# A change to a kernel

A Trainium2 kernel in Tile for eight cores. Each change is traced through the code before it is run; then its result is given, and at the end why.

## The inputs

From the reference program:

~~~python
kernel_name = 'mk_sandwich_d1_jaxref_r4_f4a655'
~~~

The reference program's inputs, by name, type and shape, before any split over the cores:

~~~text
L0_attn_x: bfloat16 [4, 1024, 256]
L0_attn_norm_w: bfloat16 [256]
L0_attn_in_proj_w: bfloat16 [256, 1024]
L0_attn_conv_w: bfloat16 [512, 1, 4]
L0_attn_dt_w: bfloat16 [512, 512]
L0_attn_dt_b: bfloat16 [512]
L0_attn_A_log: bfloat16 [512, 16]
L0_attn_B_w: bfloat16 [512, 16]
L0_attn_C_w: bfloat16 [512, 16]
L0_attn_D_skip: bfloat16 [512]
L0_attn_out_proj_w: bfloat16 [512, 256]
L0_ffn_gate_w: bfloat16 [256, 8]
L0_ffn_Wg: bfloat16 [8, 256, 704]
L0_ffn_Wu: bfloat16 [8, 256, 704]
L0_ffn_Wd: bfloat16 [8, 704, 256]
L0_ffn_Sg: bfloat16 [256, 352]
L0_ffn_Su: bfloat16 [256, 352]
L0_ffn_Sd: bfloat16 [352, 256]
~~~

## The kernel

This version passes the check below.

~~~python
import contextlib
import concourse.bass as bass
import concourse.tile as tile
from concourse import mybir
from concourse.libnrt import (
    PhysicalAddress,
    TRN2_NUM_CORES_PER_NODE,
    get_dma_mask_from_physical,
    logical_to_physical_core_id,
)
from concourse.kernels.custom_comms.operand import DstId, remote_transfer
from concourse.masks import make_identity, make_upper_triangular
F32, F16, BF = mybir.dt.float32, mybir.dt.float16, mybir.dt.bfloat16
ACT = mybir.ActivationFunctionType
OP = mybir.AluOpType
GROUPS = [list(range(8))]
ET = mybir.EngineType
T, D, DI, NS, NE, IM, ISH = 1024, 256, 512, 16, 8, 704, 352
TM = 256
NCH = 4
HC = 128
CAP = 192
NOSLOT = 1000.0
def input_shard_spec():
    return {
        "L0_attn_x": (("core_a", "core_b"), None, None),
        "L0_attn_dt_w": (None, "hbm"),
        "L0_attn_dt_b": ("hbm",),
        "L0_attn_A_log": ("hbm", None),
        "L0_attn_D_skip": ("hbm",),
    }
def core_at(arm, rank):
    base = arm.logical - arm.logical % 8
    return logical_to_physical_core_id((base + rank) % TRN2_NUM_CORES_PER_NODE, arm.node_id_4, trn_type="TRN2")
def kernel(tc, ins, outs):
    nc = tc.nc
    V, S, G, P, Y = nc.vector, nc.scalar, nc.gpsimd, nc.tensor, nc.sync
    I = {k.replace("L0_attn_", "").replace("L0_ffn_", ""): v for k, v in ins.items()}
    out = outs[0]
    pid = Y.partition_id()
    hh = Y.snap(pid % 2)
    own = Y.snap(hh * 256)
    oth = Y.snap(256 - hh * 256)
    es = contextlib.ExitStack()
    with es:
        es.enter_context(tc.manual_schedule(engines={ET.Activation, ET.DVE, ET.PE, ET.Pool, ET.SP}))
        cst = es.enter_context(tc.sbuf_pool(name="cst", bufs=1))
        big = es.enter_context(tc.sbuf_pool(name="big", bufs=1))
        st = es.enter_context(tc.sbuf_pool(name="st", bufs=4))
        dr = es.enter_context(tc.tile_pool(name="dr", bufs=1, space=bass.MemoryType.DRAM))
        pre_stack = contextlib.ExitStack()
        pre = pre_stack.enter_context(tc.sbuf_pool(name="pre", bufs=1))
        xin = pre.tile([128, 8, D], BF, name="xin")
        xsrc = I["x"][0, :, :].rearrange("(n p) d -> p n d", p=128)
        win = pre.tile([128, 2, 1024], BF, name="win")
        wsrc = I["in_proj_w"][:, :].rearrange("(k p) m -> p k m", p=128)
        cw = pre.tile([128, 4, 4], BF, name="cw")
        csrc = I["conv_w"][:, 0, :]
        wdt = pre.tile([128, 4, 256], BF, name="wdt")
        wbc = pre.tile([128, 4, 32], BF, name="wbc")
        wo = cst.tile([128, 4, 256], BF, name="wo")
        alog = pre.tile([128, 2, 16], BF, name="alog")
        S.dma_start(out=xin[:, 0:4, :], in_=xsrc[:, 0:4, :])
        S.dma_start(out=alog[:], in_=I["A_log"][:, :].rearrange("(k p) s -> p k s", p=128))
        HALF = ((0, own), (1, oth))
        for j, o in HALF:
            Y.dma_start(out=win[:, :, 512 + j * 256:512 + (j + 1) * 256], in_=wsrc[:, :, bass.ds(o + 512, 256)])
            Y.dma_start(out=win[:, :, j * 256:(j + 1) * 256], in_=wsrc[:, :, bass.ds(o, 256)])
            Y.dma_start(out=cw[:, 2 * j:2 * j + 2, :], in_=csrc[bass.ds(o, 256), :].rearrange("(k p) c -> p k c", p=128))
        nw = pre.tile([128, 2], BF, name="nw")
        S.dma_start(out=nw[:], in_=I["norm_w"][:].rearrange("(k p) -> p k", p=128))
        S.dma_start(out=xin[:, 4:8, :], in_=xsrc[:, 4:8, :])
        for j, o in HALF:
            sl = slice(2 * j, 2 * j + 2)
            Y.dma_start(out=wbc[:, sl, 0:16], in_=I["B_w"][bass.ds(o, 256), :].rearrange("(k p) c -> p k c", p=128))
            Y.dma_start(out=wbc[:, sl, 16:32], in_=I["C_w"][bass.ds(o, 256), :].rearrange("(k p) c -> p k c", p=128))
            Y.dma_start(out=wdt[:, sl, :], in_=I["dt_w"][bass.ds(o, 256), :].rearrange("(k p) c -> p k c", p=128))
        dtb = pre.tile([1, 256], BF, name="dtb")
        Y.dma_start(out=dtb[:], in_=I["dt_b"][:].rearrange("(o f) -> o f", o=1))
        dsk = pre.tile([128, 2], BF, name="dsk")
        Y.dma_start(out=dsk[:], in_=I["D_skip"][:].rearrange("(k p) -> p k", p=128))
        ident = cst.tile([128, 128], F16, name="ident")
        make_identity(nc, ident[:])
        nhalf = cst.tile([128, 8], F32, name="nhalf")
        G.memset(nhalf[:], -0.5)
        cwf = pre.tile([128, 4, 4], F32, name="cwf")
        cdg = pre.tile([128, 4, 4, 128], F16, name="cdg")
        dskf = pre.tile([128, 2], F32, name="dskf")
        ddg = pre.tile([128, 2, 128], F16, name="ddg")
        nwf = pre.tile([128, 2], F32, name="nwf")
        Aexp = pre.tile([128, 2, 16], F16, name="Aexp")
        adg = pre.tile([128, 2, NS, 128], F16, name="adg")
        wgs = big.tile([128, NE - 1, 2, IM], BF, name="wg")
        wus = big.tile([128, NE - 1, 2, IM], BF, name="wu")
        wg = [wgs[:, e] for e in range(NE - 1)]
        wu = [wus[:, e] for e in range(NE - 1)]
        sg = big.tile([128, 2, ISH], BF, name="sg")
        su = big.tile([128, 2, ISH], BF, name="su")
        sd = big.tile([128, 3, 256], BF, name="sd")
        gw = cst.tile([128, 2, 8], BF, name="gw")
        xo = cst.tile([128, NCH, D], BF, name="xo")
        def load_weights(part):
            if part == 0:
                for j, o in HALF:
                    Y.dma_start(out=wo[:, 2 * j:2 * j + 2, :], in_=I["out_proj_w"][bass.ds(o, 256), :].rearrange("(k p) c -> p k c", p=128))
                Y.dma_start(out=gw[:], in_=I["gate_w"][:, :].rearrange("(k p) e -> p k e", p=128))
                Y.dma_start(out=xo[:], in_=I["x"][0, :, :].rearrange("(c hf p) d -> hf p c d", hf=2, p=128)[bass.ds(hh, 1), :, :, :].rearrange("o p c d -> (o p) c d"))
                Y.dma_start(out=sg[:, :, 0:ISH], in_=I["Sg"][:, :].rearrange("(k p) i -> p k i", p=128))
                Y.dma_start(out=su[:, :, 0:ISH], in_=I["Su"][:, :].rearrange("(k p) i -> p k i", p=128))
                Y.dma_start(out=sd[:, 0:2, :], in_=I["Sd"][0:256, :].rearrange("(k p) d -> p k d", p=128))
                Y.dma_start(out=sd[0:96, 2, :], in_=I["Sd"][256:352, :])
            for e in range(2 * part, min(2 * part + 2, NE - 1)):
                Y.dma_start(out=wg[e], in_=I["Wg"][e].rearrange("(k p) i -> p k i", p=128))
                Y.dma_start(out=wu[e], in_=I["Wu"][e].rearrange("(k p) i -> p k i", p=128))
        ybuf = big.tile([128, 2, NCH, 2, HC], F16, name="ybuf")
        yrecv = big.tile([128, NCH, 2, HC], F16, name="yrecv")
        yown = big.tile([128, NCH, 2, HC], F16, name="yown")
        zT = big.tile([128, 2, 512], F16, name="zT")
        x1 = big.tile([128, NCH, D], F32, name="x1")
        zt = big.tile([128, NCH, D], F16, name="zt")
        mask = big.tile([128, NCH, 8], F16, name="mask")
        comb = big.tile([128, NCH, 8], F16, name="comb")
        posm = big.tile([128, NCH, 8], F16, name="posm")
        flag = big.tile([128, 1], mybir.dt.int32, name="flag")
        iota = cst.tile([128, CAP], F16, name="iota")
        G.iota(iota[:], pattern=[[1, CAP]], base=0, channel_multiplier=0, allow_small_or_imprecise_dtypes=True)
        upper = cst.tile([128, 128], F16, name="upper")
        make_upper_triangular(nc, upper[:], diag=False)
        ones = cst.tile([128, 128], F16, name="ones")
        G.memset(ones[:], 1.0)
        fin = big.tile([128, NCH, D], BF, name="fin")
        hv = V.snap(V.partition_id() % 2)
        def rstd_of(var_ap, eps, n, tag, mul=1.0):
            r = st.tile([128, n], F32, name=tag + str(n))
            V.tensor_scalar(out=r[:], in0=var_ap, scalar1=mul, scalar2=eps, op0=OP.mult, op1=OP.add)
            G.tensor_tensor(out=r[:], in0=r[:], in1=nhalf[:, 0:n], op=OP.pow)
            return r
        def stats(srcs, tag):
            n = len(srcs)
            mv = st.tile([128, n, 2], F32, name=f"mv{tag}{n}")
            s6 = st.tile([128, n, 6], F32, name=f"s6{tag}{n}")
            for i, s in enumerate(srcs):
                V.bn_stats(out=s6[:, i, :], in_=s)
            for i in range(n):
                V.bn_aggr(out=mv[:, i, :], in_=s6[:, i, :])
            return mv
        def neg_mean_r(mv, r, n, tag):
            m = st.tile([128, n], F32, name=f"nm{tag}{n}")
            V.scalar_tensor_tensor(out=m[:], in0=mv[:, :, 0], scalar=-1.0, in1=r[:], op0=OP.mult, op1=OP.mult)
            return m
        def pair_exchange(c0, c1, name):
            dst = yrecv[:, c0:c1].rearrange("p c j t -> p (c j t)")
            with tc.collective(replica_groups=GROUPS, shared_outs=[dst], sems=1, stream=name) as tcc:
                for arm in tc.SwitchCoreId([ET.Pool], n=4 * TRN2_NUM_CORES_PER_NODE):
                    rank = arm.logical % 8
                    ph = core_at(arm, rank ^ 1)
                    pa = PhysicalAddress.from_phys(ph)
                    mask = get_dma_mask_from_physical(arm.pa.phys, ph)
                    src = ybuf[:, (rank ^ 1) % 2, c0:c1].rearrange("p c j t -> p (c j t)")
                    tcc.remote_dma_fused([remote_transfer(dst_ids=[DstId(rid=pa.rid, pnc=pa.pnc)], dma_engine_mask=mask,
                                                          remote_sem=tcc.sems[0].sem, src=src, dst=dst)])
                    tcc.wait_inc(tcc.sems[0], bin(mask).count("1"), acquire=[dst])
            w = (c1 - c0) * 256
            V.tensor_copy(out=yown[:, c0:c1].rearrange("p c j t -> p (c j t)"),
                          in_=ybuf[:].rearrange("p q c j t -> p (q c j t)")[:, bass.ds(hv * 1024 + c0 * 256, w)])
        scan_psum = contextlib.ExitStack()
        pm = scan_psum.enter_context(tc.psum_pool(name="pms", bufs=2))
        pt = scan_psum.enter_context(tc.psum_pool(name="pt", bufs=3))
        py = scan_psum.enter_context(tc.psum_pool(name="py", bufs=1))
        def gate1(cs):
            ps = []
            for i, c in enumerate(cs):
                ptile = pm.tile([128, D], F32, name="px" if i % 2 else "pg")
                for k in range(4):
                    src = yown if k < 2 else yrecv
                    P.matmul(ptile[:], lhsT=src[:, c, k % 2, :], rhs=wo[:, k, :], start=(k == 0), stop=(k == 3))
                ps.append(ptile)
            n = len(cs)
            mv = stats([p[:] for p in ps], "o")
            r = rstd_of(mv[:, :, 1], 1e-5, n, "ro")
            if n > 1:
                nm = neg_mean_r(mv, r, n, "o")
            for i, c in enumerate(cs):
                if n > 1:
                    S.activation(out=x1[:, c, :], in_=ps[i][:], func=ACT.Identity, scale=r[:, i:i + 1], bias=nm[:, i:i + 1])
                else:
                    V.tensor_scalar(out=x1[:, c, :], in0=ps[i][:], scalar1=mv[:, i, 0:1], scalar2=r[:, i:i + 1], op0=OP.subtract, op1=OP.mult)
        def gate1b(cs):
            n = len(cs)
            V.tensor_tensor(out=x1[:, cs[0]:cs[0] + n, :], in0=x1[:, cs[0]:cs[0] + n, :], in1=xo[:, cs[0]:cs[0] + n, :], op=OP.add)
            mv = stats([x1[:, c, :] for c in cs], "z")
            r = rstd_of(mv[:, :, 1], 1e-5, n, "rz")
            return mv, r
        def gate2a(cs, mv, r):
            n = len(cs)
            pl = pm.tile([128, n, 8], F32, name="px")
            if n > 1:
                nm = neg_mean_r(mv, r, n, "z")
            for i, c in enumerate(cs):
                if n > 1:
                    S.activation(out=zt[:, c, :], in_=x1[:, c, :], func=ACT.Identity, scale=r[:, i:i + 1], bias=nm[:, i:i + 1])
                else:
                    V.tensor_scalar(out=zt[:, c, :], in0=x1[:, c, :], scalar1=mv[:, i, 0:1], scalar2=r[:, i:i + 1], op0=OP.subtract, op1=OP.mult)
                pz = pt.tile([128, 2, 128], F16, name="ptr")
                for k in range(2):
                    P.transpose(pz[:, k, :], zt[:, c, k * 128:(k + 1) * 128], ident[:])
                if n > 1:
                    S.activation(out=zT[:, :, c * 128:(c + 1) * 128], in_=pz[:], func=ACT.Copy)
                else:
                    V.tensor_copy(out=zT[:, :, c * 128:(c + 1) * 128], in_=pz[:])
                for k in range(2):
                    P.matmul(pl[:, i, :], lhsT=zT[:, k, c * 128:(c + 1) * 128], rhs=gw[:, k, :], start=(k == 0), stop=(k == 1))
            return pl
        def gate2b(cs, pl):
            n = len(cs)
            c0 = cs[0]
            sl = slice(c0, c0 + n)
            m8 = st.tile([128, n, 8], F32, name=f"m8{n}")
            for i in range(n):
                V.max(out=m8[:, i, :], in_=pl[:, i, :])
            V.tensor_tensor(out=mask[:, sl, :], in0=pl[:], in1=m8[:, :, 1:2].broadcast_to([128, n, 8]), op=OP.is_ge)
            lg = st.tile([128, n, 8], F32, name=f"lg{n}")
            V.tensor_tensor(out=lg[:], in0=pl[:], in1=m8[:, :, 0:1].broadcast_to([128, n, 8]), op=OP.subtract)
            pp = pm.tile([128, n, 8], F32, name="pg")
            for i, c in enumerate(cs):
                P.matmul(pp[:, i, :], lhsT=upper[:], rhs=mask[:, c, :], start=True, stop=(c == 0))
                for q in range(c):
                    P.matmul(pp[:, i, :], lhsT=ones[:], rhs=mask[:, q, :], start=False, stop=(q == c - 1))
            S.activation(out=lg[:], in_=lg[:], func=ACT.Exp)
            m2 = st.tile([128, n, 8], F32, name=f"m2{n}")
            V.tensor_scalar(out=m2[:], in0=mask[:, sl, :], scalar1=-NOSLOT, scalar2=NOSLOT, op0=OP.mult, op1=OP.add)
            V.tensor_tensor(out=posm[:, sl, :], in0=pp[:], in1=m2[:], op=OP.add)
            V.tensor_tensor(out=lg[:], in0=lg[:], in1=mask[:, sl, :], op=OP.mult)
            den = st.tile([128, n, 1], F32, name=f"den{n}")
            V.tensor_reduce(out=den[:], in_=lg[:], axis=mybir.AxisListType.X, op=OP.add)
            V.reciprocal(out=den[:], in_=den[:])
            V.tensor_tensor(out=comb[:, sl, :], in0=lg[:], in1=den[:].broadcast_to([128, n, 8]), op=OP.mult)
        def overflow_flag():
            pn = pm.tile([128, 8], F32, name="pg")
            for q in range(NCH):
                P.matmul(pn[:], lhsT=ones[:], rhs=mask[:, q, :], start=(q == 0), stop=(q == NCH - 1))
            mx = st.tile([128, 1], F32, name="mx")
            V.tensor_reduce(out=mx[:], in_=pn[:], axis=mybir.AxisListType.X, op=OP.max)
            V.tensor_scalar(out=flag[:], in0=mx[:], scalar1=CAP + 0.5, scalar2=None, op0=OP.is_gt)
        with tc.sbuf_pool(name="ph", bufs=1) as ph, tc.sbuf_pool(name="wk1", bufs=2) as wk, tc.sbuf_pool(name="w3", bufs=3) as w3, tc.sbuf_pool(name="wb", bufs=1) as wb:
            xnT = ph.tile([128, 2, T], F16, name="xnT")
            xi = ph.tile([128, 4, 4 + T], F16, name="xi")
            V.memset(xi[:, :, 0:4], 0.0)
            xc = ph.tile([128, 4, NCH, TM], F16, name="xc")
            dts = ph.tile([128, 2, NCH, 3, HC], F16, name="dts")
            us = ph.tile([128, 2, NCH, 2, HC], F16, name="us")
            ucb = {}
            ones16 = ph.tile([16, 128], F32, name="ones16")
            V.memset(ones16[:], 1.0)
            ones1 = ph.tile([1, TM], BF, name="ones1")
            V.memset(ones1[:], 1.0)
            bcd = dr.tile([NCH, 32, TM], F16, name="bcd")
            bbs, cbs, abs_, bus, hls = {}, {}, {}, {}, {}
            def norm_tiles(lo, hi):
                mv = stats([xin[:, t, :] for t in range(lo, hi)], f"p{lo}")
                r2 = rstd_of(mv[:, :, 1], 1e-11, hi - lo, "rp", mul=1.0 + 1e-6)
                return mv, r2
            def xn_part(lo, base, mv, r2):
                ptr = pt.tile([128, 2, 256], F16, name="ptr")
                for t in range(lo, lo + 2):
                    xn = wk.tile([128, D], F16, name="xn")
                    V.tensor_scalar(out=xn[:], in0=xin[:, t, :], scalar1=mv[:, t - base, 0:1], scalar2=r2[:, t - base:t - base + 1], op0=OP.subtract, op1=OP.mult)
                    for k in range(2):
                        P.transpose(ptr[:, k, (t - lo) * 128:(t - lo + 1) * 128], xn[:, k * 128:(k + 1) * 128], ident[:])
                return lo, ptr
            def xn_copy(part, eng):
                lo, ptr = part
                for k in range(2):
                    dst = xnT[:, k, lo * 128:lo * 128 + 256]
                    if eng is S:
                        S.activation(out=dst, in_=ptr[:, k, :], func=ACT.Copy, scale=nwf[:, k:k + 1])
                    else:
                        V.tensor_scalar(out=dst, in0=ptr[:, k, :], scalar1=nwf[:, k:k + 1], scalar2=None, op0=OP.mult)
            def gate(j, t0, n, name, dst):
                pg = (pt if name == "ptr" else pm).tile([128, n], F32, name=name)
                for k in range(2):
                    P.matmul(pg[:], lhsT=win[:, k, 512 + j * 128:512 + (j + 1) * 128], rhs=xnT[:, k, t0:t0 + n], start=(k == 0), stop=(k == 1))
                S.activation(out=dst, in_=pg[:], func=ACT.Silu)
            def inner(j, t0, n, name, src):
                px = pm.tile([128, n], F32, name=name)
                for k in range(2):
                    P.matmul(px[:], lhsT=win[:, k, j * 128:(j + 1) * 128], rhs=xnT[:, k, t0:t0 + n], start=(k == 0), stop=(k == 1))
                V.tensor_tensor(out=xi[:, j, 4 + t0:4 + t0 + n], in0=src, in1=px[:], op=OP.mult)
            def conv(c, j, name):
                t0 = c * TM
                pc = pm.tile([128, TM], F32, name=name)
                for k in range(4):
                    P.matmul(pc[:], lhsT=cdg[:, j, k, :], rhs=xi[:, j, t0 + 1 + k:t0 + 1 + k + TM], start=(k == 0), stop=(k == 3))
                S.activation(out=xc[:, j, c, :].rearrange("p (r k) -> p r k", r=2), in_=pc[:].rearrange("p (k r) -> p r k", r=2), func=ACT.Copy)
            prs, pcs = {}, {}
            def bcproj(c, names):
                pb = pm.tile([32, TM], F32, name=names[0])
                for k in range(4):
                    P.matmul(pb[:], lhsT=wbc[:, k, :], rhs=xc[:, k, c, :], start=(k == 0), stop=(k == 3))
                bc = wk.tile([32, TM], F16, name="bc")
                S.activation(out=bc[:], in_=pb[:], func=ACT.Copy)
                Y.dma_start(out=bcd[c], in_=bc[:])
                pc = pm.tile([16, HC], F32, name=names[1])
                for k in range(4):
                    P.matmul(pc[:], lhsT=wbc[:, k, 16:32], rhs=xc[:, k, c, 0:HC], start=(k == 0), stop=(k == 3))
                ce = wk.tile([16, HC], F32, name="ce")
                S.activation(out=ce[:], in_=pc[:], func=ACT.Copy)
                prs[c] = bc, ce
            def bcast(c):
                bbs[c] = wb.tile([128, NS, TM], F16, name="bb")
                cbs[c] = wk.tile([128, NS, TM], F16, name="cb")
                step = 8 if c == 0 else 16
                for s0 in range(0, 16, step):
                    Y.dma_start(out=bbs[c][:, s0:s0 + step, :], in_=bcd[c, s0:s0 + step, :].partition_broadcast(128))
                Y.dma_start(out=cbs[c][:], in_=bcd[c, 16:32, :].partition_broadcast(128))
            pds = {}
            def dt_mm(c, j, name):
                pd = pm.tile([128, TM], F32, name=name)
                for k in range(4):
                    P.matmul(pd[:], lhsT=wdt[:, k, j * 128:(j + 1) * 128], rhs=xc[:, k, c, :], start=(k == 0), stop=False)
                P.matmul(pd[:], lhsT=dtb[0:1, j * 128:(j + 1) * 128], rhs=ones1[:], start=False, stop=True)
                sp = wk.tile([128, TM], F32, name="sp")
                pds[c, j] = pd, sp
                S.activation(out=sp[:], in_=pd[:], func=ACT.Abs)
            def dt_log(c, j):
                pd, sp = pds[c, j]
                S.activation(out=sp[:], in_=sp[:], func=ACT.Exp, scale=-1.0)
                S.activation(out=sp[:], in_=sp[:], func=ACT.Ln, bias=1.0)
            def dt_max(c, j):
                pd, sp = pds[c, j]
                V.scalar_tensor_tensor(out=dts[:, j, c, 0:2, :].rearrange("p r k -> p (r k)"), in0=pd[:], scalar=0.0, in1=sp[:], op0=OP.max, op1=OP.add)
                V.tensor_tensor(out=dts[:, j, c, 2, :], in0=dts[:, j, c, 0, :], in1=dts[:, j, c, 1, :], op=OP.add)
            def u_mul(c, j):
                V.tensor_tensor(out=us[:, j, c].rearrange("p r k -> p (r k)"), in0=dts[:, j, c, 0:2, :].rearrange("p r k -> p (r k)"), in1=xc[:, j, c, :], op=OP.mult)
            def u_cb(c, name):
                bc, ce = prs[c]
                pr = wk.tile([16, HC], F32, name="pr")
                V.tensor_tensor(out=pr[:], in0=bc[0:16, 0:HC], in1=ce[:], op=OP.mult)
                pcb = pm.tile([128, HC], F32, name=name)
                P.matmul(pcb[:], lhsT=ones16[:], rhs=pr[:], start=True, stop=True)
                ucb[c] = wk.tile([128, 2, HC], F16, name="ucb")
                V.tensor_tensor(out=ucb[c][:], in0=us[:, :, c, 0, :], in1=pcb[:].unsqueeze(1).broadcast_to([128, 2, HC]), op=OP.mult)
            def exps(u, s0, s1):
                i, j = u // 2, u % 2
                if s0 == 0:
                    abs_[u] = w3.tile([128, 3, NS, HC], F16, name="ab")
                for s in range(s0, s1):
                    pe = pt.tile([128, 3, HC], F32, name="ptr")
                    P.matmul(pe[:].rearrange("p r k -> p (r k)"), lhsT=adg[:, j, s, :], rhs=dts[:, j, i].rearrange("p r k -> p (r k)"), start=True, stop=True)
                    S.activation(out=abs_[u][:, :, s, :], in_=pe[:], func=ACT.Exp, scale=-1.0)
            def bmul(u, s0=0, s1=NS):
                i, j = u // 2, u % 2
                if s0 == 0:
                    bus[u] = wb.tile([128, 2, NS, HC], F16, name="bu")
                for r in range(2):
                    V.tensor_tensor(out=bus[u][:, r, s0:s1, :], in0=us[:, j, i, r, :].unsqueeze(1).broadcast_to([128, s1 - s0, HC]), in1=bbs[i][:, s0:s1, r * HC:(r + 1) * HC], op=OP.mult)
            def tmul(u, s0=0, s1=NS):
                V.tensor_tensor(out=bus[u][:, 0, s0:s1, :], in0=bus[u][:, 0, s0:s1, :], in1=abs_[u][:, 1, s0:s1, :], op=OP.mult)
            def first(u, s0=0, s1=NS):
                if u >= 2:
                    if s0 == 0:
                        hls[u, "p"] = wk.tile([128, NS, 1], F16, name="hp")
                    V.tensor_tensor(out=hls[u, "p"][:, s0:s1, :], in0=abs_[u][:, 2, s0:s1, 0:1], in1=hls[u - 2][:, s0:s1, :], op=OP.mult)
                V.memset(abs_[u][:, 2, s0:s1, 0:1], 0.0)
            pbs = {}
            def bb(u, q):
                px = pm.tile([128, 4, HC], F32, name="px")
                pf = px[:].rearrange("p s k -> p (s k)")
                ss = slice(4 * q, 4 * q + 4)
                P.matmul(pf, lhsT=ident[:], rhs=bus[u][:, 1, ss, :].rearrange("p s k -> p (s k)"), start=True, stop=False)
                if u >= 2:
                    P.matmul(px[:, :, 0:1], lhsT=ident[:], rhs=hls[u, "p"][:, ss, :], start=False, stop=False)
                P.matmul(pf, lhsT=ident[:], rhs=bus[u][:, 0, ss, :].rearrange("p s k -> p (s k)"), start=False, stop=True)
                pbs[u, q] = pf
            def scan(u, q):
                ap = abs_[u][:, 2, 4 * q:4 * q + 4, :].rearrange("p s k -> p (s k)")
                V.tensor_tensor_scan(out=ap, data0=ap, data1=pbs[u, q], initial=0.0, op0=OP.mult, op1=OP.add)
                if q == 3 and u < 2 * NCH - 2:
                    hls[u] = wk.tile([128, NS, 1], F16, name=f"hl{u % 2}")
                    V.tensor_copy(out=hls[u][:], in_=abs_[u][:, 2, :, HC - 1:HC])
            def gmul(u, eng, s0=0, s1=NS):
                eng.tensor_tensor(out=abs_[u][:, 0, s0:s1, :], in0=abs_[u][:, 0, s0:s1, :], in1=cbs[u // 2][:, s0:s1, 0:HC], op=OP.mult)
            def ceven(u, eng, s0=0, s1=NS):
                a = abs_[u]
                if u < 2:
                    eng.memset(a[:, 0, s0:s1, 0:1], 0.0)
                else:
                    eng.tensor_tensor(out=a[:, 0, s0:s1, 0:1], in0=a[:, 0, s0:s1, 0:1], in1=hls[u - 2][:, s0:s1, :], op=OP.mult)
                eng.tensor_tensor(out=a[:, 0, s0:s1, 1:HC], in0=a[:, 0, s0:s1, 1:HC], in1=a[:, 2, s0:s1, 0:HC - 1], op=OP.mult)
            def codd(u, s0=0, s1=NS):
                V.tensor_tensor(out=abs_[u][:, 1, s0:s1, :], in0=abs_[u][:, 2, s0:s1, :], in1=cbs[u // 2][:, s0:s1, HC:TM], op=OP.mult)
            def ysum_parts(u):
                c, j = u // 2, u % 2
                pyt = []
                def head():
                    pyt.append(py.tile([128, TM], F32, name="py0"))
                    P.matmul(pyt[0][:], lhsT=ddg[:, j, :], rhs=xc[:, j, c, :], start=True, stop=False)
                    P.matmul(pyt[0][:, 0:HC], lhsT=ident[:], rhs=ucb[c][:, j, :], start=False, stop=False)
                def part(s0):
                    for s in range(s0, s0 + 4):
                        P.matmul(pyt[0][:].rearrange("p (r k) -> p r k", r=2), lhsT=ident[:], rhs=abs_[u][:, 0:2, s, :], start=False, stop=(s == NS - 1))
                def tail():
                    for q in range(2):
                        S.activation(out=ybuf[:, q, c, j, :].rearrange("p (k r) -> p r k", r=2), in_=pyt[0][:].rearrange("p (r q k) -> p q r k", r=2, q=2)[:, q], func=ACT.Copy)
                return [head] + [lambda s0=s0: part(s0) for s0 in range(0, NS, 4)] + [tail]
            def run(steps):
                for f in steps:
                    f()
            def weave(u, others, begin=0, per=1):
                k = 0
                for s in range(begin, NS):
                    exps(u, s, s + 1)
                    if s > begin + 1:
                        for f in others[k:k + per]:
                            f()
                        k += per
                run(others[k:])
            for q in range(14):
                warm = pm.tile([128, 512], F32, name="px")
                P.matmul(warm[:], lhsT=ident[:], rhs=ident[:].unsqueeze(1).broadcast_to([128, 4, 128]), start=True, stop=True)
            NLE = "natural_log_exp_and_others"
            mv0, r0 = norm_tiles(0, 4)
            S.preload_act_table_set(NLE)
            S.activation(out=Aexp[:], in_=alog[:], func=ACT.Exp)
            junk = st.tile([128, 8], F32, name="junk")
            S.activation(out=junk[:], in_=nhalf[:], func=ACT.Silu)
            V.tensor_copy(out=nwf[:], in_=nw[:])
            def junk_mm(n):
                for q in range(n):
                    warm = pm.tile([128, 512], F32, name="px")
                    P.matmul(warm[:], lhsT=ident[:], rhs=ident[:].unsqueeze(1).broadcast_to([128, 4, 128]), start=True, stop=True)
            sA = zt
            sB = [zT[:, 0, :], zT[:, 1, :]] + [yown[:].rearrange("p c j t -> p (c j t)")[:, q * 512:(q + 1) * 512] for q in range(2)]
            xn_copy(xn_part(0, 0, mv0, r0), S)
            xp = xn_part(2, 0, mv0, r0)
            junk_mm(3)
            V.tensor_copy(out=cwf[:], in_=cw[:])
            for j in range(4):
                if j < 2:
                    for k in range(4):
                        V.tensor_scalar(out=cdg[:, j, k, :], in0=ident[:], scalar1=cwf[:, j, k:k + 1], scalar2=None, op0=OP.mult)
                else:
                    G.tensor_tensor(out=cdg[:, j], in0=ident[:].unsqueeze(1).broadcast_to([128, 4, 128]), in1=cwf[:, j, :].unsqueeze(2).broadcast_to([128, 4, 128]), op=OP.mult)
            xn_copy(xp, V)
            sgs = [wk.tile([128, TM], F16, name=f"sg{j % 2}") for j in range(4)]
            for j in range(4):
                gate(j, 0, TM, "pg", sgs[j][:])
                inner(j, 0, TM, "px", sgs[j][:])
            for j in range(4):
                gate(j, 256, 256, "ptr", sA[:, j, :])
            mv1, r1 = norm_tiles(4, 8)
            for j in range(2):
                for q in range(2):
                    G.tensor_tensor(out=adg[:, j, q * 8:q * 8 + 8], in0=ident[:].unsqueeze(1).broadcast_to([128, 8, 128]),
                                    in1=Aexp[:, j, q * 8:q * 8 + 8].unsqueeze(2).broadcast_to([128, 8, 128]), op=OP.mult)
            for j in range(4):
                conv(0, j, "px" if j % 2 else "pg")
            bcproj(0, ("pg", "px"))
            bcast(0)
            S.preload_act_table_set(NLE)
            xp = xn_part(4, 4, mv1, r1)
            dt_mm(0, 0, "pg")
            dt_log(0, 0)
            dt_mm(0, 1, "px")
            xn_copy(xp, V)
            xp = xn_part(6, 4, mv1, r1)
            dt_max(0, 0)
            u_mul(0, 0)
            xn_copy(xp, V)
            load_weights(0)
            load_weights(1)
            exps(0, 0, 3)
            dt_log(0, 1)
            for j in range(4):
                inner(j, 256, 256, "pg", sA[:, j, :])
            def chain(q):
                bmul(0, 4 * q, 4 * q + 4)
                tmul(0, 4 * q, 4 * q + 4)
                first(0, 4 * q, 4 * q + 4)
            def cd_steps(c):
                steps = [lambda j=j: conv(c, j, "pg") for j in range(4)]
                return steps + [lambda: bcproj(c, ("pg", "pg")), lambda: dt_mm(c, 0, "pg"), lambda: dt_mm(c, 1, "pg"), lambda: dt_log(c, 0), lambda: dt_log(c, 1), lambda: bcast(c)]
            def cd_end(c):
                for j in range(2):
                    dt_max(c, j)
                    u_mul(c, j)
                u_cb(c, "pg")
            def mix(a, b):
                for k in range(max(len(a), len(b))):
                    run(a[k:k + 1] + b[k:k + 1])
            def decays(u, s0, s1):
                return [lambda s=s: exps(u, s, s + 1) for s in range(s0, s1)]
            exps(0, 3, 8)
            chain(0)
            bb(0, 0)
            chain(1)
            exps(0, 8, 12)
            bb(0, 1)
            scan(0, 0)
            dt_max(0, 1)
            chain(2)
            exps(0, 12, 16)
            bb(0, 2)
            scan(0, 1)
            chain(3)
            exps(1, 0, 3)
            bb(0, 3)
            scan(0, 2)
            gmul(0, G)
            scan(0, 3)
            ceven(0, G)
            u_mul(0, 1)
            V.tensor_copy(out=dskf[:], in_=dsk[:])
            for j in range(2):
                V.tensor_scalar(out=ddg[:, j, :], in0=ident[:], scalar1=dskf[:, j:j + 1], scalar2=None, op0=OP.mult)
            exps(1, 3, 16)
            run(cd_steps(1))
            bmul(1)
            codd(0)
            tmul(1)
            first(1)
            gmul(1, G)
            u_cb(0, "px")
            gb = lambda j, h: gate(j, 512 + h * 256, 256, "ptr", sB[j][:, h * 256:(h + 1) * 256])
            xb = lambda j, h: inner(j, 512 + h * 256, 256, "pg", sB[j][:, h * 256:(h + 1) * 256])
            U = 2 * NCH
            ahead = 0
            for u in range(1, U):
                c = u // 2 + 1
                ys = ysum_parts(u - 1)
                more = u + 1 < U
                bb(u, 0)
                bb(u, 1)
                scan(u, 0)
                if u in (1, 3, 5):
                    cd_end((u + 1) // 2)
                ex = decays(u + 1, ahead, 16) if more else []
                run(ex[0:3])
                bb(u, 2)
                scan(u, 1)
                if u in (2, 3):
                    xb(0, u - 2)
                    xb(1, u - 2)
                run(ex[3:6])
                bb(u, 3)
                scan(u, 2)
                if u in (2, 3):
                    xb(2, u - 2)
                    xb(3, u - 2)
                scan(u, 3)
                mix(ex[6:9], ys[0:3])
                mix(ex[9:12], ys[3:])
                ahead = 0
                if more:
                    ceven(u, G)
                    codd(u)
                    if u == 1:
                        run(ex[12:])
                        for q in range(8):
                            gb(q % 4, q // 4)
                        S.preload_act_table_set(NLE)
                    elif u in (2, 4):
                        mix(cd_steps(c), ex[12:])
                        load_weights(c)
                    else:
                        run(ex[12:])
                    bmul(u + 1)
                    tmul(u + 1)
                    first(u + 1)
                    gmul(u + 1, G)
                    if u + 2 < U and u not in (2, 4):
                        ahead = 3
                        exps(u + 2, 0, ahead)
                if u == 6:
                    pair_exchange(0, 3, "pairA")
            u = U - 1
            gate1([0, 1, 2])
            ceven(u, G, 10, 16)
            ceven(u, V, 0, 10)
            codd(u)
            run(ysum_parts(u))
            mvz, rz = gate1b([0, 1, 2])
            plA = gate2a([0, 1, 2], mvz, rz)
            gate2b([0, 1, 2], plA)
        pre_stack.close()
        scan_psum.close()
        pm = es.enter_context(tc.psum_pool(name="pm", bufs=2))
        pt = es.enter_context(tc.psum_pool(name="ptf", bufs=2))
        py = es.enter_context(tc.psum_pool(name="pyf", bufs=1))
        fw = es.enter_context(tc.sbuf_pool(name="fw", bufs=1))
        fk = es.enter_context(tc.sbuf_pool(name="fk", bufs=2))
        wd = fw.tile([128, NE, 6, 256], BF, name="wd")
        pmat = fw.tile([128, NCH, NE * CAP], F16, name="pmat")
        pwt = fw.tile([128, NCH, NE * CAP], F16, name="pwt")
        NT = NE * CAP // 128
        pT = fw.tile([128, NT, 512], F16, name="pT")
        dS = fw.tile([128, NT, D], F16, name="dS")
        ovf = fw.tile([128, NCH, D], F16, name="ovf")
        hbs = fw.tile([128, 3, 512], BF, name="hbs")
        every = fw.tile([128, NCH, 7, D], BF, name="every")
        for ws, n in ((wg, "Wg"), (wu, "Wu")):
            wl = fw.tile([128, 2, IM], BF, name=n)
            ws.append(wl[:])
        def build_p(t):
            pv = pmat[:, t, :].rearrange("p (e s) -> p e s", e=NE)
            for eng, a, b in ((V, 0, 2), (V, 2, NE)):
                eng.tensor_tensor(out=pv[:, a:b, :], in0=iota[:].unsqueeze(1).broadcast_to([128, b - a, CAP]),
                                  in1=posm[:, t, a:b].unsqueeze(2).broadcast_to([128, b - a, CAP]), op=OP.is_equal)
        def build_pw(t):
            pv = pmat[:, t, :].rearrange("p (e s) -> p e s", e=NE)
            wv = pwt[:, t, :].rearrange("p (e s) -> p e s", e=NE)
            G.tensor_tensor(out=wv, in0=pv, in1=comb[:, t, :].unsqueeze(2).broadcast_to([128, NE, CAP]), op=OP.mult)
        def glu(W1, W2, xk, n, dst, dims):
            ms = [(m, min(128, dims - m * 128)) for m in range((dims + 127) // 128)]
            per = 2 if 2 * n <= 512 else 1
            for a in range(0, len(ms), per):
                grp = ms[a:a + per]
                pg = pm.tile([128, per, n], F32, name="pg")
                pu = pm.tile([128, per, n], F32, name="px")
                for w, ps in ((W1, pg), (W2, pu)):
                    for i, (m, M) in enumerate(grp):
                        for k in range(2):
                            P.matmul(ps[0:M, i, :], lhsT=w[:, k, m * 128:m * 128 + M], rhs=xk(k), start=(k == 0), stop=(k == 1))
                sl = fk.tile([128, per, n], F32, name="sl" if n == CAP else "slw")
                full = [i for i, (m, M) in enumerate(grp) if M == 128]
                rest = [(i, M) for i, (m, M) in enumerate(grp) if M < 128]
                parts = ([(slice(0, len(full)), 128)] if full else []) + [(slice(i, i + 1), M) for i, M in rest]
                for si, M in parts:
                    S.activation(out=sl[0:M, si, :], in_=pg[0:M, si, :], func=ACT.Silu)
                    V.tensor_tensor(out=dst[0:M, a + si.start:a + si.stop, :], in0=sl[0:M, si, :], in1=pu[0:M, si, :], op=OP.mult)
        pair_exchange(3, 4, "pairB")
        build_p(0)
        glu(sg[:], su[:], lambda k: zT[:, k, 0:384], 384, hbs[:, :, 0:384], ISH)
        build_p(1)
        gate1([3])
        for ws, n in ((wg, "Wg"), (wu, "Wu")):
            Y.dma_start(out=ws[NE - 1], in_=I[n][NE - 1].rearrange("(k p) i -> p k i", p=128))
        V.memset(wd[0:1, 0, 0, 0:1], 0.0)
        for e in range(NE):
            Y.dma_start(out=wd[:, e, 0:5, :], in_=I["Wd"][e, 0:640, :].rearrange("(k p) d -> p k d", p=128))
            Y.dma_start(out=wd[0:64, e, 5, :], in_=I["Wd"][e, 640:704, :])
        mvz, rz = gate1b([3])
        build_p(2)
        plB = gate2a([3], mvz, rz)
        gate2b([3], plB)
        build_p(3)
        overflow_flag()
        G.memset(ovf[:], 0.0)
        glu(sg[:], su[:], lambda k: zT[:, k, 384:512], 128, hbs[:, :, 384:512], ISH)
        for t in range(NCH):
            build_pw(t)
        def send(cc, t):
            for arm in tc.SwitchCoreId([ET.Pool], n=4 * TRN2_NUM_CORES_PER_NODE):
                rank = arm.logical % 8
                p0 = core_at(arm, 0)
                if rank == 0:
                    if t == 0:
                        cc.wait_entry_barrier(synchronizes=[every[:]])
                    inc = sum(bin(get_dma_mask_from_physical(core_at(arm, q), p0)).count("1") for q in range(1, 8))
                    cc.wait_inc(cc.sems[t], inc, acquire=[every[:, t]])
                else:
                    pa = PhysicalAddress.from_phys(p0)
                    cc.remote_dma_fused([remote_transfer(dst_ids=[DstId(rid=pa.rid, pnc=pa.pnc)], dma_engine_mask=get_dma_mask_from_physical(arm.pa.phys, p0),
                                                         remote_sem=cc.sems[t].sem, src=fin[:, t, :], dst=every[:, t, rank - 1, :])])
            with tc.If(pid == 0):
                ov = out[:, t * 256:(t + 1) * 256, :].rearrange("b (hf p) d -> p hf b d", hf=2)
                Y.dma_start(out=ov[:, 0, 0], in_=fin[:, t, :])
                Y.dma_start(out=ov[:, 0, 1:4], in_=every[:, t, 1:7:2, :])
                Y.dma_start(out=ov[:, 1, 0:4], in_=every[:, t, 0:7:2, :])
        with tc.collective(replica_groups=GROUPS, shared_outs=[every[:]], sems=NCH, stream="fin") as cc:
            xgs, hbe = {}, {}
            def gather(e):
                px = pt.tile([128, 2, CAP], F32, name="ptr")
                for k in range(2):
                    for t in range(NCH):
                        P.matmul(px[:, k, :], lhsT=zt[:, t, k * 128:(k + 1) * 128], rhs=pmat[:, t, e * CAP:(e + 1) * CAP], start=(t == 0), stop=(t == NCH - 1))
                xgs[e] = fk.tile([128, 2, CAP], F16, name="xg")
                S.activation(out=xgs[e][:], in_=px[:], func=ACT.Copy)
            def expert(e):
                hbe[e] = fk.tile([128, 6, CAP], BF, name="hb")
                glu(wg[e], wu[e], lambda k: xgs[e][:, k, :], CAP, hbe[e], IM)
            def transp(j):
                ptp = pt.tile([128, 512], F16, name="ptr")
                for t in range(NCH):
                    P.transpose(ptp[:, t * 128:(t + 1) * 128], pwt[:, t, j * 128:(j + 1) * 128], ident[:])
                S.activation(out=pT[:, j, :], in_=ptp[:], func=ACT.Copy)
            def down(e):
                segs = [(0, 128), (128, 64)] if e % 2 == 0 else [(0, 64), (64, 128)]
                for s0, w in segs:
                    g = e * CAP + s0
                    j, o = g // 128, g % 128
                    if o == 0:
                        cur[0] = py.tile([128, D], F32, name=f"py{j % 2}")
                    pdn = cur[0]
                    for m in range(6):
                        K = min(128, IM - m * 128)
                        P.matmul(pdn[o:o + w, :], lhsT=hbe[e][0:K, m, s0:s0 + w], rhs=wd[0:K, e, m, :], start=(m == 0), stop=(m == 5))
                    if o + w == 128:
                        S.activation(out=dS[:, j, :], in_=pdn[:], func=ACT.Copy)
            cur = [None]
            gather(0)
            gather(1)
            for e in range(NE):
                expert(e)
                if e + 2 < NE:
                    gather(e + 2)
                if e > 0:
                    down(e - 1)
                if e >= 2:
                    transp(2 * e - 4)
                    transp(2 * e - 3)
            down(NE - 1)
            full = nc.values_load(flag[0:1, 0:1], engines=[ET.PE, ET.Activation, ET.DVE], min_val=0, max_val=1)
            with tc.If(full > 0):
                cov = fw.tile([128, NCH, 8], F16, name="cov")
                V.tensor_scalar(out=cov[:], in0=posm[:], scalar1=CAP - 0.5, scalar2=None, op0=OP.is_gt)
                V.tensor_tensor(out=cov[:], in0=cov[:], in1=comb[:], op=OP.mult)
                combT = fw.tile([8, 512], F16, name="combT")
                pcT = pt.tile([8, 512], F16, name="ptr")
                for c in range(NCH):
                    P.transpose(pcT[:, c * 128:(c + 1) * 128], cov[:, c, :], ident[:])
                V.tensor_copy(out=combT[:], in_=pcT[:])
                sel = fw.tile([8, 8, 128], F16, name="sel")
                V.tensor_copy(out=sel[:], in_=ident[0:8, 0:8].unsqueeze(2).broadcast_to([8, 8, 128]))
                acc = [(py if t < 2 else pt).tile([128, D], F32, name=f"py{t}" if t < 2 else "ptr") for t in range(4)]
                for e in range(NE):
                    hb = fw.tile([128, 6, 512], BF, name="hbd")
                    xs = fw.tile([128, 2, 512], F16, name="xs")
                    pcb = pm.tile([128, 512], F32, name="px")
                    P.matmul(pcb[:], lhsT=sel[:, e, :], rhs=combT[:], start=True, stop=True)
                    V.tensor_tensor(out=xs[:], in0=zT[:], in1=pcb[:].unsqueeze(1).broadcast_to([128, 2, 512]), op=OP.mult)
                    for m in range(6):
                        M = min(128, IM - m * 128)
                        pg = pm.tile([128, 512], F32, name="pg")
                        pu = pm.tile([128, 512], F32, name="px")
                        for k in range(2):
                            P.matmul(pg[0:M], lhsT=wg[e][:, k, m * 128:m * 128 + M], rhs=zT[:, k, :], start=(k == 0), stop=(k == 1))
                        for k in range(2):
                            P.matmul(pu[0:M], lhsT=wu[e][:, k, m * 128:m * 128 + M], rhs=xs[:, k, :], start=(k == 0), stop=(k == 1))
                        sl = fw.tile([128, 512], F32, name="sld")
                        S.activation(out=sl[0:M], in_=pg[0:M], func=ACT.Silu)
                        V.tensor_tensor(out=hb[0:M, m, :], in0=sl[0:M], in1=pu[0:M], op=OP.mult)
                    for m in range(6):
                        M = min(128, IM - m * 128)
                        for t in range(4):
                            P.matmul(acc[t][:], lhsT=hb[0:M, m, t * 128:(t + 1) * 128], rhs=wd[0:M, e, m, :], start=(e == 0 and m == 0), stop=(e == NE - 1 and m == 5))
                for t in range(4):
                    V.tensor_copy(out=ovf[:, t, :], in_=acc[t][:])
            for t in range(NCH):
                po = pm.tile([128, D], F32, name="pg" if t % 2 else "px")
                P.matmul(po[:], lhsT=ident[:], rhs=ovf[:, t, :], start=True, stop=False)
                for m in range(3):
                    K = min(128, ISH - m * 128)
                    P.matmul(po[:], lhsT=hbs[0:K, m, t * 128:(t + 1) * 128], rhs=sd[0:K, m, :], start=False, stop=False)
                for j in range(NT):
                    P.matmul(po[:], lhsT=pT[:, j, t * 128:(t + 1) * 128], rhs=dS[:, j, :], start=False, stop=(j == NT - 1))
                mv = stats([po[:]], "f")
                r = rstd_of(mv[:, :, 1], 1e-5, 1, "rf")
                nm = neg_mean_r(mv, r, 1, "f")
                f = fk.tile([128, D], F32, name="f")
                S.activation(out=f[:], in_=po[:], func=ACT.Identity, scale=r[:, 0:1], bias=nm[:, 0:1])
                V.tensor_tensor(out=fin[:, t, :], in0=f[:], in1=x1[:, t, :], op=OP.add)
                send(cc, t)
~~~

## The check

Each version is built for the chip and then run in the instruction-level simulator with its race detector on. The run must end, and the outputs must be finite and agree with the reference within bounds. A version can fail by a data race, a semaphore race, a deadlock, NaN or inf, wrong values, a read of memory that it has not written, or a refusal by the build. The simulator fills memory that was never written with NaN and refuses most reads of bytes that still belong to an earlier tile. Tile gives a tile its slot at its first write; tiles of one tag take their slots in the order in which the code first writes them, while other ready work may be reordered; a deadlock over slots is found when the kernel is built.

## Change 1, to the kernel above

~~~diff
--- before.py
+++ after.py
@@ -170,11 +170,13 @@
         def gate1(cs):
             ps = []
             for i, c in enumerate(cs):
-                ptile = pm.tile([128, D], F32, name="px" if i % 2 else "pg")
+                ptile = pt.tile([128, D], F32, name="ptr")
                 for k in range(4):
                     src = yown if k < 2 else yrecv
                     P.matmul(ptile[:], lhsT=src[:, c, k % 2, :], rhs=wo[:, k, :], start=(k == 0), stop=(k == 3))
                 ps.append(ptile)
+            return ps
+        def gate1n(cs, ps):
             n = len(cs)
             mv = stats([p[:] for p in ps], "o")
             r = rstd_of(mv[:, :, 1], 1e-5, n, "ro")
@@ -479,106 +481,158 @@
                 first(0, 4 * q, 4 * q + 4)
             def cd_steps(c):
                 steps = [lambda j=j: conv(c, j, "pg") for j in range(4)]
-                return steps + [lambda: bcproj(c, ("pg", "pg")), lambda: dt_mm(c, 0, "pg"), lambda: dt_mm(c, 1, "pg"), lambda: dt_log(c, 0), lambda: dt_log(c, 1), lambda: bcast(c)]
+                return steps + [lambda: (bcproj(c, ("pg", "pg")), bcast(c)), lambda: dt_mm(c, 0, "pg"), lambda: dt_mm(c, 1, "pg"), lambda: dt_log(c, 0), lambda: dt_log(c, 1)]
             def cd_end(c):
                 for j in range(2):
                     dt_max(c, j)
+                for j in range(2):
                     u_mul(c, j)
-                u_cb(c, "pg")
             def mix(a, b):
                 for k in range(max(len(a), len(b))):
                     run(a[k:k + 1] + b[k:k + 1])
             def decays(u, s0, s1):
                 return [lambda s=s: exps(u, s, s + 1) for s in range(s0, s1)]
-            exps(0, 3, 8)
+            def decays(u, s0, s1):
+                return [lambda s=s: exps(u, s, s + 1) for s in range(s0, s1)]
+            def nxt(u):
+                bmul(u)
+                tmul(u)
+                first(u)
+                gmul(u, G)
+            exps(0, 3, 16)
             chain(0)
+            chain(1)
             bb(0, 0)
-            chain(1)
-            exps(0, 8, 12)
             bb(0, 1)
+            chain(2)
             scan(0, 0)
-            dt_max(0, 1)
-            chain(2)
-            exps(0, 12, 16)
+            exps(1, 0, 3)
             bb(0, 2)
+            chain(3)
             scan(0, 1)
-            chain(3)
-            exps(1, 0, 3)
+            exps(1, 3, 6)
             bb(0, 3)
+            gmul(0, G)
             scan(0, 2)
-            gmul(0, G)
             scan(0, 3)
             ceven(0, G)
-            u_mul(0, 1)
-            V.tensor_copy(out=dskf[:], in_=dsk[:])
-            for j in range(2):
-                V.tensor_scalar(out=ddg[:, j, :], in0=ident[:], scalar1=dskf[:, j:j + 1], scalar2=None, op0=OP.mult)
-            exps(1, 3, 16)
+            exps(1, 6, 16)
             run(cd_steps(1))
             bmul(1)
             codd(0)
             tmul(1)
             first(1)
             gmul(1, G)
-            u_cb(0, "px")
             gb = lambda j, h: gate(j, 512 + h * 256, 256, "ptr", sB[j][:, h * 256:(h + 1) * 256])
             xb = lambda j, h: inner(j, 512 + h * 256, 256, "pg", sB[j][:, h * 256:(h + 1) * 256])
+            bb(1, 0)
+            bb(1, 1)
+            scan(1, 0)
+            cd_end(1)
+            exps(2, 0, 3)
+            bb(1, 2)
+            scan(1, 1)
+            exps(2, 3, 6)
+            bb(1, 3)
+            scan(1, 2)
+            V.tensor_copy(out=dskf[:], in_=dsk[:])
+            for j in range(2):
+                V.tensor_scalar(out=ddg[:, j, :], in0=ident[:], scalar1=dskf[:, j:j + 1], scalar2=None, op0=OP.mult)
+            u_cb(0, "pg")
+            u_cb(1, "pg")
+            scan(1, 3)
+            ceven(1, G)
+            codd(1)
+            mix(decays(2, 6, 16), ysum_parts(0))
+            for q in range(3):
+                gb(q, 0)
+            nxt(2)
+            bb(2, 0)
+            bb(2, 1)
+            scan(2, 0)
+            gb(3, 0)
+            for j in range(4):
+                gb(j, 1)
+            S.preload_act_table_set(NLE)
+            bb(2, 2)
+            scan(2, 1)
+            exps(3, 0, 3)
+            xb(0, 0)
+            xb(1, 0)
+            exps(3, 3, 5)
+            bb(2, 3)
+            scan(2, 2)
+            exps(3, 5, 7)
+            xb(2, 0)
+            xb(3, 0)
+            scan(2, 3)
+            ceven(2, G)
+            codd(2)
+            mix(decays(3, 7, 16), ysum_parts(1))
+            cd = cd_steps(2)
+            run(cd[:5])
+            nxt(3)
             U = 2 * NCH
-            ahead = 0
-            for u in range(1, U):
+            for u in range(3, U - 1):
                 c = u // 2 + 1
-                ys = ysum_parts(u - 1)
-                more = u + 1 < U
                 bb(u, 0)
                 bb(u, 1)
+                if u in (3, 5):
+                    run(cd[5:])
                 scan(u, 0)
-                if u in (1, 3, 5):
-                    cd_end((u + 1) // 2)
-                ex = decays(u + 1, ahead, 16) if more else []
+                if u in (3, 5):
+                    cd_end(c)
+                ahead = 3 if u in (4, 6) else 0
+                ex = decays(u + 1, ahead, 16)
                 run(ex[0:3])
                 bb(u, 2)
                 scan(u, 1)
-                if u in (2, 3):
-                    xb(0, u - 2)
-                    xb(1, u - 2)
-                run(ex[3:6])
+                run(ex[3:5])
+                if u == 3:
+                    xb(0, 1)
+                    xb(1, 1)
                 bb(u, 3)
                 scan(u, 2)
-                if u in (2, 3):
-                    xb(2, u - 2)
-                    xb(3, u - 2)
+                if u == 3:
+                    xb(2, 1)
+                    xb(3, 1)
                 scan(u, 3)
-                mix(ex[6:9], ys[0:3])
-                mix(ex[9:12], ys[3:])
-                ahead = 0
-                if more:
-                    ceven(u, G)
-                    codd(u)
-                    if u == 1:
-                        run(ex[12:])
-                        for q in range(8):
-                            gb(q % 4, q // 4)
-                        S.preload_act_table_set(NLE)
-                    elif u in (2, 4):
-                        mix(cd_steps(c), ex[12:])
-                        load_weights(c)
-                    else:
-                        run(ex[12:])
-                    bmul(u + 1)
-                    tmul(u + 1)
-                    first(u + 1)
-                    gmul(u + 1, G)
-                    if u + 2 < U and u not in (2, 4):
-                        ahead = 3
-                        exps(u + 2, 0, ahead)
-                if u == 6:
-                    pair_exchange(0, 3, "pairA")
+                ceven(u, G)
+                codd(u)
+                if u in (3, 5):
+                    u_cb(c, "pg")
+                mix(ex[5:], ysum_parts(u - 1))
+                if u == 4:
+                    cd = cd_steps(3)
+                    run(cd[:5])
+                if u in (2, 4):
+                    load_weights(c)
+                if u == 3:
+                    load_weights(2)
+                nxt(u + 1)
+                if u in (3, 5):
+                    exps(u + 2, 0, 3)
             u = U - 1
-            gate1([0, 1, 2])
-            ceven(u, G, 10, 16)
-            ceven(u, V, 0, 10)
-            codd(u)
+            pair_exchange(0, 3, "pairA")
+            bb(u, 0)
+            bb(u, 1)
+            scan(u, 0)
+            ys = ysum_parts(u - 1)
+            run(ys[:2])
+            bb(u, 2)
+            scan(u, 1)
+            codd(u, 0, 4)
+            run(ys[2:])
+            bb(u, 3)
+            scan(u, 2)
+            codd(u, 4, 8)
+            ceven(u, G, 0, 8)
+            psA = gate1([0, 1, 2])
+            scan(u, 3)
+            ceven(u, V, 8, 16)
+            codd(u, 8, 16)
             run(ysum_parts(u))
+            gate1n([0, 1, 2], psA)
             mvz, rz = gate1b([0, 1, 2])
             plA = gate2a([0, 1, 2], mvz, rz)
             gate2b([0, 1, 2], plA)
@@ -632,7 +686,7 @@
         build_p(0)
         glu(sg[:], su[:], lambda k: zT[:, k, 0:384], 384, hbs[:, :, 0:384], ISH)
         build_p(1)
-        gate1([3])
+        gate1n([3], gate1([3]))
         for ws, n in ((wg, "Wg"), (wu, "Wu")):
             Y.dma_start(out=ws[NE - 1], in_=I[n][NE - 1].rearrange("(k p) i -> p k i", p=128))
         V.memset(wd[0:1, 0, 0, 0:1], 0.0)
~~~

### Trace

1. The diff, hunk by hunk.
 - `gate1` now allocates from `pt` tag `ptr` (3 PSUM slots) and returns `ps`; the statistics and `x1` writes move to `gate1n`.
 - `cd_steps` moves `bcast(c)` next to `bcproj` (tags `bb`, `cb`, DRAM `bcd`).
 - `cd_end` does both `dt_max`, then both `u_mul`; `u_cb` leaves it.
 - `decays` is defined twice, identically; `nxt(u)` groups `bmul`, `tmul`, `first`, `gmul`.
 - The opening for unit 0 is rewritten: `exps(0, 3, 16)`, chains, `bb`, scans, and `exps(1, ...)` in three pieces. Lines removed there include `dt_max(0, 1)` and `u_mul(0, 1)`.
 - Units 1 and 2 are unrolled by hand, with `ddg`, `u_cb(0)`, `u_cb(1)`, the `gb` and `xb` calls.
 - The loop runs u = 3..6; unit 7 is written out, with `pair_exchange(0, 3, "pairA")` at its front.
 - The late call becomes `gate1n([3], gate1([3]))`.

2. `gate1` in `ptr`. For `[0, 1, 2]` it holds three `[128, 256]` F32 tiles, all three `ptr` slots. Does anything need a `ptr` slot before `gate1n` frees them? After it come `scan(u, 3)`, `ceven`, `codd` and `ysum_parts(7)`, which uses `py0`. `gate2a` takes `ptr` only after `gate1n`, whose Scalar reads release the tiles. The last exps of unit 7 run at u = 6. No slot cycle here. The later `gate1([3])` uses the rebound `pt` (`ptf`, 2 slots), with its own read directly after.

3. `bcast` moved earlier. `bb` has one slot, so `bcast(2)` must wait for the last reader of `bbs[1]`, which is `bmul(3)`. In the new text `run(cd[:5])` precedes `nxt(3)`. Can the sync-queue DMA and `bmul(3)` wait on each other? `bmul(3)` needs `us[:, 1, 1]` from `cd_end(1)`, `bbs[1]` loaded earlier, and the `bus` slot freed by `bb(2, 3)`; none comes from sync instructions behind `bcast(2)`. `load_weights` sits after it on that queue but its buffers are not needed by unit 3. For `bcast(3)` at u = 4 the reader is `bmul(5)`, in `nxt(5)`, of the same form. The `cb` tag has two slots: `cbs[2]` replaces `cbs[0]`, last read by `codd(1)`, already issued. The wait resolves.

4. The `ab` tag, three slots. Unit 3 takes the slot of unit 0: `exps(3, 0, 3)` follows `mix(decays(2, 6, 16), ysum_parts(0))`, whose last matmul reads `abs_[0]`. Unit 4 follows `ysum_parts(1)`. At u = 3, `exps(5, 0, 3)` follows `ysum_parts(2)`; at u = 5, `exps(7, 0, 3)` follows `ysum_parts(4)`. The decay ranges are whole: unit 2 is 0-3, 3-6, 6-16; unit 3 is 0-3, 3-5, 5-7, 7-16; unit 4 starts at 0 in u = 3; unit 5 starts with 0-3 and continues from 3.

5. The `px` and `pg` tags, two slots each. `bb(u, 0)` and `bb(u, 1)` fill both `px` slots; `bb(u, 2)` comes after `scan(u, 0)`, `bb(u, 3)` after `scan(u, 1)`. For `pg`, `dt_mm(c, 0)` and `dt_mm(c, 1)` hold both until `cd_end(c)`. Chunk 1 goes `run(cd_steps(1))` to `cd_end(1)` with no other `pg` allocation between; `xb` and `u_cb` come later. At u = 3, `xb` comes after `cd_end(2)`. Each allocation finds its release.

6. `u_cb` moved. `u_cb(0)` reads `prs[0]` after `bcproj(1)` has allocated; `bc` and `ce` have two slots, so both chunks live together, and `bcproj(2)` comes later. `ysum_parts(0)` reads `ucb[0]` and `ddg` after both are written in program order. But `u_cb(0)` takes `in0=us[:, :, c, 0, :]`, that is both values of j for c = 0. Who writes `us[:, 1, 0]`?

7. Writers of `us` and `dts`, listed. `dts[:, j, c]` is written only by `dt_max(c, j)`, and `us[:, j, c]` only by `u_mul(c, j)`. Calls left in the new text: `dt_max(0, 0)` and `u_mul(0, 0)` in the unchanged prelude, and `cd_end(1)`, `cd_end(c)` with c = 2 at u = 3 and c = 3 at u = 5. The removed lines `-            dt_max(0, 1)` and `-            u_mul(0, 1)` have no added counterpart. Could an unshown hunk hold them? The first hunk adds two lines at 170, and the second starts at 479 before and 481 after, so nothing changed between. The second hunk covers the rest of the schedule. No line writes `dts[:, 1, 0]` or `us[:, 1, 0]`.

8. Readers of those bytes. `exps(1, 0, 3)` has u = 1, so i = 0 and j = 1; its matmul has `rhs=dts[:, j, i].rearrange(...)`, which is `dts[:, 1, 0]`, 3 x 128 F16 per partition. `dt_log(0, 1)` still computes `sp`, but that tile is now read by nobody. `dts` is a tile of `ph` with one buffer and no memset, so the region keeps the NaN fill. `bmul(1)` also reads `us[:, 1, 0]`, as does `u_cb(0)`. The first of these reads on the tensor queue is the matmul for s = 0 of unit 1, after `bb(0, 1)`. It has no producer to wait for, so it runs on every schedule.

9. Propagation, were the read let through: the matmul result goes through Exp into `abs_[1]`, the scan, and `ybuf`, then into all outputs. Nothing masks it.

10. `pairA` at the front of unit 7 sends chunks 0 to 2, written by units 0 to 5; the tail of `ysum_parts(5)` ran at u = 6. No early send there.

11. Weighing. Slot reuse and the moved exchange hold up. The missing pair `dt_max(0, 1)`, `u_mul(0, 1)` is certain: the version is forecast to fail at the first `exps(1, ...)` matmul, which reads a part of `dts` never written. The fault is the unwritten read itself; NaN downstream would be its second face.

Verdict before the run: it reads memory that it has not written, or goes out of bounds (chance of passing: 2 in 100).

### Result

The version read memory that it had not written, or went out of bounds.

~~~text
concourse.bass_interp.WorkerFailure: Worker process crashed during simulation: 1 (exit code 1), 2 (exit code 1), 3 (exit code 1), 4 (exit code 1), 5 (exit code 1), 6 (exit code 1), 7 (exit code 1), 8 (exit code 1)
Worker 1 raised RuntimeError: Attempt to read data for sbuf tensor dts_208 (id: 49) accessed memory that's uninitialized
(The other workers' errors are in this exception's `raised`, and on stderr.)
~~~

## Trying a fix

Step 7 of the trace found this fault. Worker 1's `dts_208 (id: 49)` is the `dts` tile of step 8, read at `dts[:, 1, 0]` without a writer; workers 2 to 8 crashed too. The repair restores both producers ahead of `exps(1, 0, 3)`.

~~~diff
--- before.py
+++ after.py
@@ -507,4 +507,6 @@
             chain(2)
             scan(0, 0)
+            dt_max(0, 1)
+            u_mul(0, 1)
             exps(1, 0, 3)
             bb(0, 2)
~~~

`dts[:, 1, 0]` is written before unit 1's exponents, and `us[:, 1, 0]` before `bmul(1)` and `u_cb(0, "pg")`. The new risk is a cycle over the two `px` slots, one held by `dt_mm(0, 1, "px")`; yet `scan(0, 0)` needs only `bb(0, 0)`, and `dt_max(0, 1)` then frees the slot. `dt_max` also frees `sp` before chunk 1. Counts of `ab`, `pg`, `cb` and `ucb` hold, so a hidden second fault is the smaller risk. Chance of passing: 90 in 100.

The patched version passed the check.

The run confirms that restoring both calls is enough. Neither was tested alone, and the patched version was not run on a chip. The patch cures the fault. It gives up a little freedom on Vector: `u_mul(0, 1)` now precedes `chain(3)`, though it could stand just before `bmul(1)`. The forecast's "`scan(0, 0)` needs only `bb(0, 0)`" is false: its `data0` is `abs_[0][:, 2, 0:4, :]`, which comes from `exps(0, 0, 3)`, from s = 3 of `exps(0, 3, 16)`, and from the memset in `chain(0)`. All of these stand before `bb(0, 1)` in the code, as do the exponents that `chain(1)` and `chain(2)` need, so the slot is still freed.

## Why change 1 failed

A read is ordered only after writes that the program contains. Where no line writes the bytes, no schedule can supply them, and here the check refuses the matmul's read by its rule on memory never written.

Before the change, `dt_max(0, 1)` after `scan(0, 0)` and `u_mul(0, 1)` after `ceven(0, G)` protected unit 1's reads. A chip would be harmed too (not run): by the code, unit 1 would use stale SBUF bytes as its step sizes, and the error would reach `ybuf`.

The trace in hindsight. The forecast was right. Steps 7 and 8 decided it, and both hold.

The patched version's pass settles the slot doubts of steps 2 to 5.

To carry over. When a schedule is rewritten by hand and per-index helper calls are removed, list for each buffer every (chunk, half) index that a remaining call still writes, and compare it with the indices that the moved readers use.
